# A change to a kernel

A Trainium2 kernel in raw Bass. Each change is traced through the code before it is run; then its result is given, and at the end why.

## The inputs

From the reference program:

~~~python
kernel_name = 'mk_gnn_resnorm_d4_gnn_r64_679e37'
~~~

The reference program's inputs, by name, type and shape:

~~~text
x: float32 [20000, 256]
src: int32 [5000]
dst: int32 [5000]
edge_attr_64: float32 [5000, 64]
L0_gnn_Wq: float32 [256, 256]
L0_gnn_bq: float32 [256]
L0_gnn_Wk: float32 [256, 256]
L0_gnn_bk: float32 [256]
L0_gnn_Wv: float32 [256, 256]
L0_gnn_bv: float32 [256]
L0_gnn_Wskip: float32 [256, 256]
L0_gnn_bskip: float32 [256]
L0_gnn_gamma: float32 [256]
L0_gnn_beta_ln: float32 [256]
L1_gnn_W: float32 [256, 256]
L1_gnn_W_e: float32 [64, 256]
L1_gnn_att_src: float32 [8, 32]
L1_gnn_att_dst: float32 [8, 32]
L1_gnn_att_edge: float32 [8, 32]
L1_gnn_bias: float32 [256]
L1_gnn_gamma: float32 [256]
L1_gnn_beta: float32 [256]
L2_gnn_W_in: float32 [256, 256]
L2_gnn_b_in: float32 [256]
L2_gnn_W_agg: float32 [3, 256, 256]
L2_gnn_W_self: float32 [3, 256, 256]
L2_gnn_b_hid: float32 [3, 256]
L2_gnn_W_out: float32 [256, 256]
L2_gnn_b_out: float32 [256]
L3_gnn_W1: float32 [256, 512]
L3_gnn_b1: float32 [512]
L3_gnn_W2: float32 [512, 512]
L3_gnn_b2: float32 [512]
L3_gnn_W3: float32 [512, 256]
L3_gnn_b3: float32 [256]
~~~

## The kernel

This version passes the check below. Parts that the changes do not touch are left out, as marked.

~~~python
from contextlib import ExitStack
import concourse.bass as bass
from concourse import mybir
F32 = mybir.dt.float32
I32 = mybir.dt.int32
U32 = mybir.dt.uint32
BF16 = mybir.dt.bfloat16
ALU = mybir.AluOpType
ACT = mybir.ActivationFunctionType
AX = mybir.AxisListType
P = 128
R = 125
J = 4
C = R * J
D = 256
DB = D // P
EPS = 1e-5
BIG = 1e30
def rows_of(table, n):
    return table[bass.ds(n * C, C), :].rearrange("(j p) d -> p j d", p=R)
def wide(row, j=J):
    return row.unsqueeze(1).broadcast_to([row.shape[0], j, row.shape[1]])
def wait(e, s, value):
    e.wait_ge(s, value)
    e.nop(nofuse=True)
def transposes(e, K, out, rows, blocks, width=P):
    for k in range(blocks):
        for j in range(J):
            last = e.transpose(out[0:width, k, j * R:(j + 1) * R],
                               rows[:, j, k * width:(k + 1) * width], K["ident"][0:R, 0:R])
    return last
def product_T(e, out, w, m, xT, blocks, first=True, last=True):
    for k in range(blocks):
        mm = e.matmul(out, w[:, k, m * P:(m + 1) * P], xT[:, k, :],
                      start=first and k == 0, stop=last and k == blocks - 1)
    return mm
def product_rows(e, out, w, xT, blocks, aggT=None, ident=None):
    for j in range(J):
        if aggT is None:
            for k in range(blocks):
                mm = e.matmul(out[0:R, j, :], xT[:, k, j * R:(j + 1) * R], w[:, k, :],
                              start=k == 0, stop=k == blocks - 1)
        else:
            for m in range(DB):
                half = out[0:R, j, m * P:(m + 1) * P]
                for k in range(blocks):
                    e.matmul(half, xT[:, k, j * R:(j + 1) * R], w[:, k, m * P:(m + 1) * P],
                             start=k == 0, stop=False)
                mm = e.matmul(half, aggT[:, m, j * R:(j + 1) * R], ident[:, :], start=False, stop=True)
    return mm
def agg_rows(e, out, aggT, ident):
    for j in range(J):
# ... lines 53 to 59 stand in the diff
    wait(e, L["s_stats"], t)
# ... lines 61 to 71 stand in the diff
    e.wait_ge(L["s_vare"], t)
    e.tensor_tensor(L["rstd"][:, :], L["vare"][:, :], K["mhalf"][:, :], ALU.pow).then_inc(L["s_rstd"], 1)
def ln_buffers(sb, sem, name):
    return dict(
        stats=sb(f"{name}_stats", [R, J, 6]), mv=sb(f"{name}_mv", [R, J, 2]),
        vare=sb(f"{name}_vare", [R, J]), rstd=sb(f"{name}_rstd", [R, J]),
        s_stats=sem(f"{name}_s_stats"), s_var=sem(f"{name}_s_var"),
        s_vare=sem(f"{name}_s_vare"), s_rstd=sem(f"{name}_s_rstd"))
def scopes(nc, ctx, name):
    def sb(n, s, d=F32):
        return ctx.enter_context(nc.sbuf_tensor(f"{name}_{n}", s, d))
    def ps(n, s, d=F32):
        return ctx.enter_context(nc.psum_tensor(f"{name}_{n}", s, d))
    sems = []
    def sem(n):
        sems.append(nc.alloc_semaphore(name=f"{name}_{n}"))
        return sems[-1]
    def done():
        if sems:
            nc.clear_and_free_semaphores(sems)
            nc.all_engine_barrier()
    ctx.callback(done)
    return sb, ps, sem
def load_constants(nc, K, A):
    mats = {"Wq": A["L0_gnn_Wq"], "Wk": A["L0_gnn_Wk"], "Wv": A["L0_gnn_Wv"], "Wskip": A["L0_gnn_Wskip"],
            "W": A["L1_gnn_W"], "W_in": A["L2_gnn_W_in"], "W_out": A["L2_gnn_W_out"],
            "W1": A["L3_gnn_W1"], "W2": A["L3_gnn_W2"], "W3": A["L3_gnn_W3"]}
    for l in range(3):
        mats[f"Wagg{l}"] = A["L2_gnn_W_agg"][l]
        mats[f"Wself{l}"] = A["L2_gnn_W_self"][l]
    cols = {"bq": A["L0_gnn_bq"], "bk": A["L0_gnn_bk"], "bv": A["L0_gnn_bv"], "b_in": A["L2_gnn_b_in"],
            "b1": A["L3_gnn_b1"], "b2": A["L3_gnn_b2"]}
    for l in range(3):
        cols[f"b_hid{l}"] = A["L2_gnn_b_hid"][l]
    rows = {"bskip": A["L0_gnn_bskip"], "gamma0": A["L0_gnn_gamma"], "beta0": A["L0_gnn_beta_ln"],
            "bias1": A["L1_gnn_bias"], "gamma1": A["L1_gnn_gamma"], "beta1": A["L1_gnn_beta"],
            "b_out": A["L2_gnn_b_out"], "b3": A["L3_gnn_b3"]}
    sb = K["sb"]
    for n, m in mats.items():
        K[n] = sb(n, [P, m.shape[0] // P, m.shape[1]])
    for n, m in cols.items():
        K[n] = sb(n, [P, m.shape[0] // P])
    for n, m in rows.items():
        K[n] = sb(n, [R, m.shape[0]])
    K["ident"] = sb("ident", [P, P])
    K["mhalf"] = sb("mhalf", [R, J])
    with ExitStack() as ctx:
        sem = scopes(nc, ctx, "const")[2]
        s_w, s_i0, s_i1 = sem("s_w"), sem("s_i0"), sem("s_i1")
        block = ctx.enter_context(nc.Block())
        @block.sync
        def _(e):
            for n, m in mats.items():
                e.dma_start(K[n][:, :, :], m.rearrange("(k p) n -> p k n", p=P)).then_inc(s_w, 16)
            for n, m in cols.items():
                e.dma_start(K[n][:, :], m.rearrange("(k p) -> p k", p=P),
                            allow_slow_non_contiguous=True).then_inc(s_w, 16)
            for n, m in rows.items():
                e.dma_start(K[n][:, :], m.unsqueeze(0).broadcast_to([R, m.shape[0]])).then_inc(s_w, 16)
            e.wait_ge(s_w, 16 * (len(mats) + len(cols) + len(rows)))
        @block.gpsimd
        def _(e):
            e.memset(K["mhalf"][:, :], -0.5)
            e.memset(K["ident"][:, :], 0.0).then_inc(s_i0, 1)
            e.wait_ge(s_i0, 1)
            e.affine_select(out=K["ident"][:, :], in_=K["ident"][:, :], compare_op=ALU.not_equal, fill=1.0,
                            base=0, pattern=[[-1, P]], channel_multiplier=1).then_inc(s_i1, 1)
def dense(nc, K, A, N):
    chunks = N // C
    RING = 2
    with ExitStack() as ctx:
        sb, ps, sem = scopes(nc, ctx, "dense")
        xr, xb, u = sb("xr", [R, J, D]), sb("xb", [R, J, D]), sb("u", [R, J, D])
        v = sb("v", [R, J, D])
        x1, x2, x3 = sb("x1", [R, J, D]), sb("x2", [R, J, D]), sb("x3", [R, J, D])
        t3, o, z = sb("t3", [R, J, D]), sb("o", [R, J, D]), sb("z", [R, J, D])
        xT, x2T, x3T = sb("xT", [P, DB, C]), sb("x2T", [P, DB, C]), sb("x3T", [P, DB, C])
        h = [sb(f"h{i}", [P, DB, C]) for i in range(2)]
        g1, g2 = sb("g1", [P, 2 * DB, C]), sb("g2", [P, 2 * DB, C])
        pF = ps("pF", [P, DB, 512])
        pG = ps("pG", [P, J, D])
        pO = ps("pO", [P, J, D])
# ... lines 154 to 163 stand in the diff
                                                sem("s_x3T"), sem("s_x3Tc"))
        s_z, s_za, s_zr, s_zb, s_out, s_st = (sem("s_z"), sem("s_za"), sem("s_zr"), sem("s_zb"),
                                              sem("s_out"), sem("s_st"))
        s_out0 = sem("s_out0")
        groups = [(K["W_in"], x2T, DB, m, K["b_in"], h[0], False) for m in range(DB)]
        for l in range(3):
            groups += [(K[f"Wself{l}"], h[l % 2], DB, m, K[f"b_hid{l}"], h[(l + 1) % 2], True)
                       for m in range(DB)]
        hL = h[1]
        G2 = len(groups)
        groups += [(K["W1"], x3T, DB, m, K["b1"], g1, True) for m in range(2 * DB)]
        groups += [(K["W2"], g1, 2 * DB, m, K["b2"], g2, True) for m in range(2 * DB)]
        G = len(groups)
        block = ctx.enter_context(nc.Block())
        @block.sync
        def _(e):
            e.dma_start(xr[:], rows_of(A["x"], 0)).then_inc(s_x, 16)
            with e.Fori(0, chunks - 1) as c:
                wait(e, s_t0, c + 1)
                e.dma_start(xr[:], rows_of(A["x"], c + 1)).then_inc(s_x, 16)
                wait(e, s_out, c + 1)
                e.dma_start(rows_of(A["out"], c), o[:]).then_inc(s_st, 16)
            e.wait_ge(s_out, chunks)
            e.dma_start(rows_of(A["out"], chunks - 1), o[:]).then_inc(s_st, 16)
            e.wait_ge(s_st, 16 * chunks + 1)
        def pe_front_x(e, c):
            wait(e, s_x, 16 * c + 16)
            transposes(e, K, pF, xr, DB).then_inc(s_xT, 1)
        def pe_front_skip(e, c):
            wait(e, s_xTc, c + 1)
            product_rows(e, pG, K["Wskip"], xT, DB).then_inc(s_skip, 1)
        def pe_front_x2(e, c):
            wait(e, s_x2, c + 1)
            transposes(e, K, pF, x2, DB).then_inc(s_x2T, 1)
        def pe_group(e, c, g):
            w, xin, nb, m, _, _, _ = groups[g]
            first_of_layer = g == 0 or groups[g - 1][1] is not xin
            wait(e, s_ev, c * G + (RING + g if first_of_layer else g + 1))
            product_T(e, ring[:, g % RING, 0:C], w, m, xin, nb).then_inc(s_mm, 1)
        def pe_back_1(e, c):
            wait(e, s_x2Tc, c + 1)
            for g in range(G2):
                pe_group(e, c, g)
            wait(e, s_ev, c * G + G2 + RING)
            product_rows(e, pO, K["W_out"], hL, DB).then_inc(s_o, 1)
        def pe_back_2(e, c):
            wait(e, s_x3, c + 1)
            transposes(e, K, pF, x3, DB).then_inc(s_x3T, 1)
            wait(e, s_x3Tc, c + 1)
            for g in range(G2, G):
                pe_group(e, c, g)
            wait(e, s_ev, c * G + G + RING)
            product_rows(e, pO, K["W3"], g2, 2 * DB).then_inc(s_z, 1)
        @block.tensor
        def _(e):
            pe_front_x(e, 0)
# ... lines 220 to 228 stand in the diff
            pe_back_2(e, chunks - 1)
        def act_evac(e, c, g):
            _, _, _, m, bias, out, relu = groups[g]
            e.wait_ge(s_mm, c * G + g + 1)
            e.activation(out[:, m, :], ring[:, g % RING, 0:C], ACT.Relu if relu else ACT.Identity,
                         bias=bias[:, m:m + 1]).then_inc(s_ev, 1)
        def act_front_x(e, c):
            e.wait_ge(s_xT, c + 1)
            e.activation(xT[:, :, :], pF[:, :, 0:C], ACT.Copy).then_inc(s_xTc, 1)
        def act_gelu(e, c):
            e.wait_ge(s_u, c + 1)
            e.activation(v[:, :, :], u[:, :, :], ACT.Gelu).then_inc(s_g, 1)
        def act_front_x2(e, c):
            e.wait_ge(s_x2T, c + 1)
            e.activation(x2T[:, :, :], pF[:, :, 0:C], ACT.Copy).then_inc(s_x2Tc, 1)
        @block.scalar
        def _(e):
            e.sem_inc(s_ev, RING)
            act_front_x(e, 0)
            act_gelu(e, 0)
            act_front_x2(e, 0)
            def act_back_1(c):
                for g in range(G2):
                    act_evac(e, c, g)
            def act_back_2(c):
                e.wait_ge(s_x3T, c + 1)
                e.activation(x3T[:, :, :], pF[:, :, 0:C], ACT.Copy).then_inc(s_x3Tc, 1)
                for g in range(G2, G):
                    act_evac(e, c, g)
            def act_final(c):
# ... lines 259 to 267 stand in the diff
            act_back_1(chunks - 1)
            act_back_2(chunks - 1)
            act_final(chunks - 1)
        def dve_front_u(e, c):
# ... lines 272 to 287 stand in the diff
            e.tensor_tensor(t3[:, :, :], pO[0:R, :, :], wide(K["b_out"][:, :]), ALU.add).then_inc(s_oa, 1)
            e.wait_ge(s_oa, c + 1)
            e.tensor_tensor(t3[:, :, :], t3[:, :, :], x2[:, :, :], ALU.add).then_inc(s_ob, 1)
            e.wait_ge(s_ob, c + 1)
            ln_vector(e, K, LB, 2 * c + 1, t3, x3).then_inc(s_x3, 1)
        def dve_back_2(e, c):
            e.drain()
            e.wait_ge(s_z, c + 1)
            e.tensor_tensor(z[:, :, :], pO[0:R, :, :], wide(K["b3"][:, :]), ALU.add).then_inc(s_za, 1)
            e.wait_ge(s_zr, c + 1)
            e.tensor_tensor(t3[:, :, :], z[:, :, :], x3[:, :, :], ALU.add).then_inc(s_zb, 1)
            e.wait_ge(s_zb, c + 1)
            ln_vector(e, K, LB, 2 * c + 2, t3, z).then_inc(s_out0, 1)
# ... lines 301 to 346 stand in the diff
            ln_pool(e, K, LB, 2 * (chunks - 1) + 2)
            pool_out(chunks - 1)
TILES = 40
U = 8
FAR = 1 << 17
def column_loop(e, K, body):
    with e.Fori(0, TILES // U) as i:
        body(i)
def rank_edges(nc, K, A, name, key, table):
    E = key.shape[0]
    with ExitStack() as ctx:
        sb, ps, sem = scopes(nc, ctx, name)
        keyI, keyF = sb("keyI", [R, E], I32), sb("keyF", [R, E])
        count, before = sb("count", [R, 2 * E]), sb("before", [R, 2 * E], BF16)
        less = sb("less", [R, E], BF16)
        srcC, dstC, keyC = sb("srcC", [R, TILES], I32), sb("dstC", [R, TILES], I32), sb("keyC", [R, TILES])
        rank, rankU = sb("rank", [R, TILES]), sb("rankU", [R, TILES], U32)
        pay = sb("pay", [R, TILES, 4], I32)
        idx8, pay8 = sb("idx8", [R, U], U32), sb("pay8", [R, U, 4], I32)
        s_ld, s_count, s_pos, s_rank, s_c8, s_sc = (sem("s_ld"), sem("s_count"), sem("s_pos"),
                                                    sem("s_rank"), sem("s_c8"), sem("s_sc"))
        block = ctx.enter_context(nc.Block())
        @block.sync
        def _(e):
            e.dma_start(keyI[:], key.unsqueeze(0).broadcast_to([R, E])).then_inc(s_ld, 16)
            for c, a in ((srcC, A["src"]), (dstC, A["dst"])):
                e.dma_start(c[:], a.rearrange("(t p) -> p t", p=R), allow_slow_non_contiguous=True)\
                    .then_inc(s_ld, 16)
        @block.vector
        def _(e):
            e.wait_ge(s_ld, 48)
            e.tensor_copy(keyF[:], keyI[:])
            e.tensor_copy(keyC[:], (srcC if key is A["src"] else dstC)[:])
            e.wait_ge(s_pos, 1)
            e.tensor_copy(pay[:, :, 0], srcC[:])
            e.tensor_copy(pay[:, :, 1], dstC[:])
            e.wait_ge(s_count, 1)
            e.tensor_scalar(before[:], count[:], float(E), 0.5, ALU.is_lt, ALU.mult)
            e.drain()
            with e.Fori(0, TILES) as t:
                e.scalar_tensor_tensor(out=less[:], in0=keyF[:], scalar=keyC[:, bass.ds(t, 1)],
                                       in1=before[:, bass.ds(t * (-R) + E, E)], op0=ALU.subtract,
                                       op1=ALU.is_lt, accum_out=rank[:, bass.ds(t, 1)])
                e.drain()
            e.tensor_copy(rankU[:], rank[:]).then_inc(s_rank, 1)
        @block.gpsimd
        def _(e):
            e.memset(pay[:], 0)
            e.drain()
            e.iota(pay[:, :, 2], pattern=[[R, TILES]], base=0, channel_multiplier=1).then_inc(s_pos, 1)
            e.iota(count[:], pattern=[[1, 2 * E]], base=0, channel_multiplier=-1,
                   allow_small_or_imprecise_dtypes=True).then_inc(s_count, 1)
            e.wait_ge(s_rank, 1)
            def body(i):
                e.tensor_copy(idx8[:], rankU[:, bass.ds(i * U, U)])
                e.tensor_copy(pay8[:], pay[:, bass.ds(i * U, U), :]).then_inc(s_c8, 1)
                wait(e, s_c8, i + 1)
                for k in range(U):
                    e.indirect_dma_start(table, bass.IndirectOffsetOnAxis(ap=idx8[:, k:k + 1], axis=0),
                                         pay8[:, k, :], None).then_inc(s_sc, 16)
                wait(e, s_sc, i * (16 * U) + 16 * U)
            column_loop(e, K, body)
def load_sorted(nc, K, A, S):
    with ExitStack() as ctx:
        sb, ps, sem = scopes(nc, ctx, "sorted")
        rows = [sb(f"rows{i}", [R, TILES, 4], I32) for i in range(2)]
        keyT = [sb(f"keyT{i}", [TILES, R]) for i in range(2)]
        pk = ps("pk", [P, 2, 512])
        zero = sb("zero", [R, 4 * K["N"] // R])
        s_ld, s_col, s_T, s_Tc, s_st, s_z, s_ord = (sem("s_ld"), sem("s_col"), sem("s_T"), sem("s_Tc"),
                                                    sem("s_st"), sem("s_z"), sem("s_ord"))
        block = ctx.enter_context(nc.Block())
        @block.sync
        def _(e):
            for i in range(2):
                e.dma_start(rows[i][:], S["edges"][i].rearrange("(t p) w -> p t w", p=R)).then_inc(s_ld, 16)
            e.wait_ge(s_z, 1)
            e.dma_start(S["nodes"].rearrange("(p a) w -> p (a w)", p=R), zero[:]).then_inc(s_st, 16)
            e.wait_ge(s_Tc, 1)
            for i in range(2):
# ... lines 427 to 451 left out
        sb, ps, sem = scopes(nc, ctx, name)
# ... lines 453 to 465 left out
def node_maps(nc, K, A, S):
    E, N = K["E"], K["N"]
    with ExitStack() as ctx:
        sb, ps, sem = scopes(nc, ctx, "maps")
# ... lines 470 to 493 left out
        def _(e):
# ... lines 495 to 497 left out
            for i in range(2):
                if i:
                    e.wait_ge(s_c, 1)
                e.tensor_tensor_scan(cnt[:], seg[i][:, 0:E], one[:, 0:1].broadcast_to([P, E]), 0.0,
                                     ALU.mult, ALU.add).then_inc(s_cnt, 1)
            e.wait_ge(s_c, 2)
            e.wait_ge(s_pos, 1)
            for i in range(2):
# ... lines 506 to 509 left out
                e.tensor_scalar(atF[:], (K["dstF"][0] if i == 0 else K["srcF"][1])[:], 2.0, float(i),
                                ALU.mult, ALU.add)
                e.drain()
                e.scalar_tensor_tensor(out=atF[:], in0=same[i][:], scalar=float(FAR), in1=atF[:],
                                       op0=ALU.mult, op1=ALU.add)
# ... lines 515 to 519 left out
            def map1(n, out):
                a, b = info[n][:, :, 0], info[n][:, :, 2]
                e.tensor_tensor(tmp[0][:], a, b, ALU.subtract)
                e.tensor_scalar(tmp[1][:], a, 0.0, None, ALU.is_gt)
                e.drain()
                e.scalar_tensor_tensor(out=tmp[2][:], in0=tmp[0][:], scalar=-float(E), in1=tmp[1][:],
                                       op0=ALU.add, op1=ALU.mult)
# ... lines 527 to 532 left out
            def map2(n, out):
                a, b = info[n][:, :, 0], info[n][:, :, 2]
                e.tensor_tensor(tmp[0][:], b, a, ALU.subtract)
                e.tensor_scalar(tmp[1][:], b, 0.0, None, ALU.is_gt)
                e.drain()
                e.scalar_tensor_tensor(out=tmp[2][:], in0=tmp[0][:], scalar=float(E), in1=tmp[1][:],
                                       op0=ALU.add, op1=ALU.mult)
# ... lines 540 to 551 left out
            e.scalar_tensor_tensor(out=tmp[0][:], in0=same[0][:], scalar=float(FAR), in1=K["dstF"][0][:],
                                   op0=ALU.mult, op1=ALU.add)
# ... lines 554 to 558 left out
            e.scalar_tensor_tensor(out=tmp[3][:], in0=tmp[2][:], scalar=float(FAR), in1=K["srcF"][1][:],
                                   op0=ALU.mult, op1=ALU.add)
# ... lines 561 to 566 left out
            e.tensor_tensor(K["norm3"][:], tmp[2][:], tmp[3][:], ALU.mult)
            e.tensor_tensor(K["self3"][:], tmp[3][:], tmp[3][:], ALU.mult)
# ... lines 569 to 614 left out
def att_weights(nc, K, A):
    with ExitStack() as ctx:
        sb, ps, sem = scopes(nc, ctx, "att")
        We = sb("We", [64, D])
        att = {n: sb(n, [P, D]) for n in ("src", "dst", "edge")}
# ... lines 620 to 622 left out
        drams = {"src": A["L1_gnn_att_src"], "dst": A["L1_gnn_att_dst"], "edge": A["L1_gnn_att_edge"]}
# ... lines 624 to 630 left out
        def _(e):
            e.wait_ge(s_ld, 64)
            for n, out in (("src", K["WAs"]), ("dst", K["WAd"])):
                e.drain()
                e.tensor_tensor(prod[:], K["W"][:, :, :], att[n][:].unsqueeze(1).broadcast_to([P, DB, D]), ALU.mult)
# ... lines 636 to 638 left out
            e.tensor_tensor(prod[0:64, 0, :], We[:], att["edge"][0:64, :], ALU.mult)
# ... lines 640 to 660 left out
def edge_scan(e, seg, n, src, agg, carry, blocks):
    for k in range(blocks):
        e.tensor_tensor_scan(agg[:, k, :], seg[:, bass.ds(n * C, C)], src[:, k, 0:C], carry[:, k:k + 1],
                             ALU.mult, ALU.add)
    e.drain()
    return e.tensor_copy(carry[:, 0:blocks], agg[:, :, C - 1])
def times_columns(e, rows, col, n, width):
    return e.tensor_tensor(rows[:], rows[:], col[:, bass.ds(n * J, J)].unsqueeze(2).broadcast_to([R, J, width]),
                           ALU.mult)
def scores0(nc, K, A, S, alpha):
    with ExitStack() as ctx:
        sb, ps, sem = scopes(nc, ctx, "sc0")
# ... lines 673 to 730 left out
        def _(e):
            with e.Fori(0, n_chunks) as n:
                e.wait_ge(s_q, n + 1)
                for m in range(DB):
                    v = e.scalar_tensor_tensor(out=prod[:, m, :], in0=p[3][:, m, 0:C], scalar=K["bk"][:, m:m + 1],
                                               in1=qT[:, m, :], op0=ALU.add, op1=ALU.mult)
                v.then_inc(s_pr, 1)
                e.wait_ge(s_al, n + 1)
                e.tensor_scalar(alpha[0:4, bass.ds(n * C, C)], p[1][0:4, 0, 0:C], 0.125, None, ALU.mult)\
# ... lines 740 to 742 left out
        sb, ps, sem = scopes(nc, ctx, "sc1")
# ... lines 744 to 801 left out
def softmax(nc, K, name, H, seg, alpha, adst):
    E = K["E"]
    with ExitStack() as ctx:
        sb, ps, sem = scopes(nc, ctx, name)
# ... lines 806 to 812 left out
        def _(e):
            e.tensor_scalar(fr, sg, 1.0, BIG, ALU.subtract, ALU.mult)
            if adst is not None:
                ad = adst[0:H, :]
                e.tensor_tensor(mm, sg[:, 1:E + 1], ad, ALU.mult)
                e.drain()
                e.tensor_tensor(mm, ad, mm, ALU.subtract)
                e.drain()
                e.tensor_tensor_scan(ad[:, ::-1], sg[:, E:0:-1], mm[:, ::-1], 0.0, ALU.mult, ALU.add)
# ... lines 822 to 824 left out
                e.scalar_tensor_tensor(out=al, in0=al, scalar=0.2, in1=al, op0=ALU.mult, op1=ALU.max)
# ... lines 826 to 830 left out
            e.tensor_tensor(al, al, mm, ALU.subtract).then_inc(s_sub, 1)
            e.wait_ge(s_exp, 1)
            e.tensor_tensor_scan(mm, sg[:, 0:E], al, 0.0, ALU.mult, ALU.add)
# ... lines 834 to 840 left out
            e.tensor_tensor(al, al, mm, ALU.mult)
# ... lines 842 to 845 left out
def layer0_rows(nc, K, A, S, seg, attn):
    with ExitStack() as ctx:
        sb, ps, sem = scopes(nc, ctx, "l0")
        ow, xb, u, v, x1 = (sb(n, [R, J, D]) for n in ("ow", "xb", "u", "v", "x1"))
# ... lines 850 to 853 left out
        L = ln_buffers(sb, sem, "l0")
        s_go, s_idx, s_row, s_lin, s_T, s_Tc, s_ex, s_ag, s_r, s_u, s_g, s_n, s_xb, s_ga, s_t, s_x1, s_st = (
            sem(n) for n in ("s_go", "s_idx", "s_row", "s_lin", "s_T", "s_Tc", "s_ex", "s_ag", "s_r", "s_u",
                             "s_g", "s_n", "s_xb", "s_ga", "s_t", "s_x1", "s_st"))
# ... lines 858 to 861 left out
        def _(e):
            for base, msg in parts:
                with e.Fori(base, base + half) as n:
# ... lines 865 to 867 left out
                    wait(e, s_x1, n + 1)
                    e.dma_start(rows_of(S["X1"], n), x1[:]).then_inc(s_st, 16)
                    wait(e, s_st, n * 16 + 16)
        @block.gpsimd
        def _(e):
            for base, msg in parts:
                with e.Fori(base, base + half) as n:
# ... lines 875 to 877 left out
                    e.tensor_tensor(xb[:], ow[:], wide(K["beta0"][:, :]), ALU.add).then_inc(s_xb, 1)
                    ln_pool(e, K, L, 2 * n + 1)
                    e.wait_ge(s_n, n + 1)
                    e.tensor_tensor(u[:], u[:], wide(K["gamma0"][:, :]), ALU.mult).then_inc(s_ga, 1)
                    e.wait_ge(s_xb, n + 1)
                    e.wait_ge(s_ga, n + 1)
                    e.tensor_tensor(u[:], u[:], xb[:], ALU.add).then_inc(s_t, 1)
                    ln_pool(e, K, L, 2 * n + 2)
# ... lines 886 to 902 left out
        def _(e):
            with e.Fori(0, 2 * half) as n:
                e.wait_ge(s_T, n + 1)
                e.activation(owT[:], pT[:, :, 0:C], ACT.Copy).then_inc(s_Tc, 1)
                e.wait_ge(s_u, n + 1)
                e.activation(v[:], u[:], ACT.Gelu).then_inc(s_g, 1)
        @block.vector
        def _(e):
            e.memset(carry[:], 0.0)
            e.drain()
            for base, msg in parts:
                with e.Fori(base, base + half) as n:
                    if msg:
                        wait(e, s_ex, n + 1)
                        e.wait_ge(s_lin, n * 16 + 16)
                        e.tensor_tensor(vT[:], vT[:], pE[:, :, 0:C], ALU.mult)
# ... lines 919 to 921 left out
                    e.tensor_tensor(u[:], pR[0:R, :, :], wide(K["bskip"][:, :]), ALU.add).then_inc(s_u, 1)
                    e.wait_ge(s_g, n + 1)
                    ln_vector(e, K, L, 2 * n + 1, v, u).then_inc(s_n, 1)
                    e.wait_ge(s_t, n + 1)
                    ln_vector(e, K, L, 2 * n + 2, u, x1).then_inc(s_x1, 1)
                    e.drain()
def layer1_rows(nc, K, A, S, seg, attn):
    with ExitStack() as ctx:
        sb, ps, sem = scopes(nc, ctx, "l1")
        x1, xb, u, v, x2, h = (sb(n, [R, J, D]) for n in ("x1", "xb", "u", "v", "x2", "h"))
# ... lines 932 to 935 left out
        L = ln_buffers(sb, sem, "l1")
        s_b, s_lin, s_ex, s_ag, s_r, s_y, s_ya, s_xb, s_n, s_ga, s_t, s_x2, s_T, s_Tc, s_h, s_hc, s_st = (
            sem(n) for n in ("s_b", "s_lin", "s_ex", "s_ag", "s_r", "s_y", "s_ya", "s_xb", "s_n", "s_ga",
                             "s_t", "s_x2", "s_T", "s_Tc", "s_h", "s_hc", "s_st"))
# ... lines 940 to 944 left out
        def _(e):
            e.dma_start(b_in[:], A["L2_gnn_b_in"].unsqueeze(0).broadcast_to([R, D])).then_inc(s_b, 16)
            for base, msg in parts:
                with e.Fori(base, base + half) as n:
                    e.dma_start(x1[:], rows_of(S["X1"], n)).then_inc(s_lin, 16)
                    if msg:
                        e.dma_start(vT[:], S["V"][bass.ds(n, 1)].rearrange("o p k c -> p (o k) c")).then_inc(s_v, 16)
                    wait(e, s_x2, n + 1)
                    e.dma_start(rows_of(S["X2"], n), x2[:]).then_inc(s_st, 16)
# ... lines 954 to 957 left out
        def _(e):
            for base, msg in parts:
                with e.Fori(base, base + half) as n:
                    wait(e, s_lin, n * 16 + 16)
                    e.tensor_tensor(u[:], x1[:], wide(K["bias1"][:, :]), ALU.add).then_inc(s_y, 1)
                    e.tensor_tensor(xb[:], x1[:], wide(K["beta1"][:, :]), ALU.add).then_inc(s_xb, 1)
                    ln_pool(e, K, L, 2 * n + 1)
                    e.wait_ge(s_n, n + 1)
                    e.tensor_tensor(v[:], v[:], wide(K["gamma1"][:, :]), ALU.mult).then_inc(s_ga, 1)
                    e.wait_ge(s_xb, n + 1)
                    e.wait_ge(s_ga, n + 1)
                    e.tensor_tensor(v[:], v[:], xb[:], ALU.add).then_inc(s_t, 1)
                    ln_pool(e, K, L, 2 * n + 2)
        @block.tensor
        def _(e):
            for base, msg in parts:
                with e.Fori(base, base + half) as n:
# ... lines 975 to 982 left out
                    e.wait_ge(s_x2, n + 1)
                    transposes(e, K, pT, x2, DB).then_inc(s_T, 1)
# ... lines 985 to 992 left out
        def _(e):
# ... lines 994 to 996 left out
            for base, msg in parts:
                with e.Fori(base, base + half) as n:
                    if msg:
                        wait(e, s_ex, n + 1)
                        e.wait_ge(s_v, n * 16 + 16)
                        e.tensor_tensor(vT[:], vT[:], pE[:, :, 0:C], ALU.mult)
# ... lines 1003 to 1005 left out
                        e.wait_ge(s_y, n + 1)
                        e.tensor_tensor(u[:], u[:], pR[0:R, :, :], ALU.add)
                        e.drain()
                    else:
                        wait(e, s_y, n + 1)
                    ln_vector(e, K, L, 2 * n + 1, u, v).then_inc(s_n, 1)
                    e.wait_ge(s_t, n + 1)
                    ln_vector(e, K, L, 2 * n + 2, v, x2).then_inc(s_x2, 1)
                    e.wait_ge(s_h, n + 1)
                    e.tensor_tensor(h[:], pR[0:R, :, :], wide(b_in[:, :]), ALU.add).then_inc(s_hc, 1)
                    e.drain()
def layer2_rows(nc, K, A, S, seg, l):
    tail = l == 2
    with ExitStack() as ctx:
        sb, ps, sem = scopes(nc, ctx, f"l2{l}")
        ow, ms, h, x2, u, x3 = (sb(n, [R, J, D]) for n in ("ow", "ms", "h", "x2", "u", "x3"))
# ... lines 1022 to 1027 left out
        L = ln_buffers(sb, sem, "l2")
        s_b, s_go, s_idx, s_own, s_x2, s_msg, s_w, s_T, s_M, s_Tc, s_ag, s_r, s_b1, s_h, s_hT, s_hTc, s_o, s_x3, s_st = (
            sem(n) for n in ("s_b", "s_go", "s_idx", "s_own", "s_x2", "s_msg", "s_w", "s_T", "s_M", "s_Tc",
# ... lines 1031 to 1037 left out
        def _(e):
            e.dma_start(bias[:], A["L2_gnn_b_hid"][l].unsqueeze(0).broadcast_to([R, D])).then_inc(s_b, 16)
            for base, msg in parts:
                with e.Fori(base, base + half) as n:
# ... lines 1042 to 1044 left out
                    if tail and not msg:
                        e.dma_start(x2[:], rows_of(S["X2"], n)).then_inc(s_x2, 16)
# ... lines 1047 to 1054 left out
        def _(e):
            for base, msg in parts:
                with e.Fori(base, base + half) as n:
                    wait(e, s_go, n + 1)
                    if msg:
# ... lines 1060 to 1064 left out
                        if tail:
                            gather(e, S["X2"], K["ownB"], idxb[2], x2, m, s_idx, m * g + 2, s_x2G)
                    if tail:
                        ln_pool(e, K, L, n + 1)
# ... lines 1069 to 1107 left out
        def _(e):
# ... lines 1109 to 1111 left out
            for base, msg in parts:
                with e.Fori(base, base + half) as n:
# ... lines 1114 to 1120 left out
                    e.tensor_tensor(u[:], pR[0:R, :, :], wide(bias[:, :]), ALU.add).then_inc(s_b1, 1)
                    if tail:
                        wait(e, s_o, n + 1)
                        e.tensor_tensor(u[:], pR2[0:R, :, :], wide(K["b_out"][:, :]), ALU.add)
                        e.drain()
                        rows_there(e, n, base, msg, s_x2, s_x2G)
                        e.tensor_tensor(u[:], u[:], x2[:], ALU.add)
                        e.drain()
                        ln_vector(e, K, L, n + 1, u, x3).then_inc(s_x3, 1)
                    e.drain()
def layer3_rows(nc, K, A, S, seg, l):
    with ExitStack() as ctx:
        sb, ps, sem = scopes(nc, ctx, f"l3{l}")
# ... lines 1134 to 1148 left out
        L = ln_buffers(sb, sem, "l3")
        s_b, s_go, s_idx, s_own, s_x3, s_msg, s_w, s_T, s_M, s_ag, s_tT, s_r, s_b1, s_g, s_gT, s_gTc, s_z, s_zc, s_st, s_out = (
            sem(n) for n in ("s_b", "s_go", "s_idx", "s_own", "s_x3", "s_msg", "s_w", "s_T", "s_M", "s_ag",
                             "s_tT", "s_r", "s_b1", "s_g", "s_gT", "s_gTc", "s_z", "s_zc", "s_st", "s_out"))
# ... lines 1153 to 1155 left out
        src = [S["X3"], S["G"], S["Z"]][l]
        vec = [A["L3_gnn_b1"], A["L3_gnn_b2"], A["L3_gnn_b3"]][l]
        G = 16 * J
# ... lines 1159 to 1171 left out
        def _(e):
            e.dma_start(bias[:], vec.unsqueeze(0).broadcast_to([R, vec.shape[0]])).then_inc(s_b, 16)
            for base, msg in parts:
                with e.Fori(base, base + half) as n:
                    e.sem_inc(s_go, 1)
                    if not (msg and l == 0):
                        e.dma_start(ow[:], rows_of(src, n)).then_inc(s_own, 16)
                    if l == 2 and not msg:
                        e.dma_start(x3[:], rows_of(S["X3"], n)).then_inc(s_x3, 16)
                    if l == 0:
                        wait(e, s_g, n + 1)
# ... lines 1183 to 1191 left out
        def _(e):
            for base, msg in parts:
                with e.Fori(base, base + half) as n:
                    wait(e, s_go, n + 1)
                    if l < 2 and msg:
                        g_ = 1 + (l == 0)
                        gather(e, src, K["m2s"] if l == 0 else K["m1s"], idxb[0], ms, n, s_idx, n * g_ + 1, s_msg)
                        if l == 0:
                            gather(e, src, K["ownA"], idxb[1], ow, n, s_idx, n * g_ + 2, s_ownG)
                    if l == 2:
                        if msg:
                            gather(e, src, K["m1s"], idxb[0], ms, n, s_idx, 3 * n + 1, s_msg)
# ... lines 1204 to 1209 left out
                        ln_pool(e, K, L, n + 1)
# ... lines 1211 to 1216 left out
        def _(e):
            for base, msg in parts:
                with e.Fori(base, base + half) as n:
# ... lines 1220 to 1239 left out
                    if l == 1:
                        e.wait_ge(s_g, n + 1)
# ... lines 1242 to 1245 left out
        def _(e):
            with e.Fori(0, 2 * half) as n:
                e.wait_ge(s_b1, n + 1)
                e.activation(g[:], u[:], ACT.Relu).then_inc(s_g, 1)
# ... lines 1250 to 1254 left out
        def _(e):
# ... lines 1256 to 1258 left out
            for base, msg in parts:
                with e.Fori(base, base + half) as n:
# ... lines 1261 to 1279 left out
                    else:
# ... lines 1281 to 1286 left out
                        e.tensor_tensor(u[:], ow[:], wide(bias[:, :]), ALU.add).then_inc(s_b1, 1)
                        wait(e, s_g, n + 1)
# ... lines 1289 to 1291 left out
                        ln_vector(e, K, L, n + 1, u, z).then_inc(s_out, 1)
                    e.drain()
def build(nc, A):
    K = {}
    N, _ = A["x"].shape
    E = A["src"].shape[0]
# ... lines 1298 to 1300 left out
    S = dict(
# ... lines 1302 to 1307 left out
        G=scratch("G", [2 * E, 2 * D]), Z=scratch("Z", [2 * E, D]))
    with ExitStack() as ctx:
# ... lines 1310 to 1322 left out
        rank_edges(nc, K, A, "rank0", A["dst"], S["edges"][0])
        rank_edges(nc, K, A, "rank1", A["src"], S["edges"][1])
# ... lines 1325 to 1349 left out
_INS = ['x', 'src', 'dst', 'edge_attr_64', 'L0_gnn_Wq', 'L0_gnn_bq', 'L0_gnn_Wk', 'L0_gnn_bk', 'L0_gnn_Wv',
# ... lines 1351 to 1371 left out
~~~

## The check

Each version is built for the chip and then run in the instruction-level simulator with its race detector on. The run must end, and the outputs must be finite and agree with the reference within bounds. A version can fail by a data race, a semaphore race, a deadlock, NaN or inf, wrong values, a read of memory that it has not written, or a refusal by the build. The simulator fills memory that was never written with NaN and refuses most reads of bytes that still belong to an earlier tile.

## Change 1, to the kernel above

~~~diff
--- before.py
+++ after.py
@@ -53,7 +53,7 @@
         for k in range(DB):
             mm = e.transpose(out[0:R, j, k * P:(k + 1) * P], aggT[:, k, j * R:(j + 1) * R], ident[:, :])
     return mm
-def ln_vector(e, K, L, t, src, dst):
+def ln_stats(e, L, t, src):
     for j in range(J):
         ins = e.bn_stats(L["stats"][:, j, :], src[:, j, :])
     ins.then_inc(L["s_stats"], 1)
@@ -61,11 +61,26 @@
     for j in range(J):
         ins = e.bn_aggr(L["mv"][:, j, :], L["stats"][:, j, :])
     ins.then_inc(L["s_var"], 1)
+def ln_scale(e, L, t, src, dst):
     e.wait_ge(L["s_rstd"], t)
     for j in range(J):
         ins = e.tensor_scalar(dst[:, j, :], src[:, j, :], L["mv"][:, j, 0:1], L["rstd"][:, j:j + 1],
                               ALU.subtract, ALU.mult)
     return ins
+def ln_affine(e, L, t, src, gamma, plus, dst):
+    wait(e, L["s_var"], t)
+    for j in range(J):
+        e.scalar_tensor_tensor(out=dst[:, j, :], in0=src[:, j, :], scalar=L["mv"][:, j, 0:1], in1=gamma[:, :],
+                               op0=ALU.subtract, op1=ALU.mult)
+    e.drain()
+    e.wait_ge(L["s_rstd"], t)
+    for j in range(J):
+        ins = e.scalar_tensor_tensor(out=dst[:, j, :], in0=dst[:, j, :], scalar=L["rstd"][:, j:j + 1],
+                                     in1=plus[:, j, :], op0=ALU.mult, op1=ALU.add)
+    return ins
+def ln_vector(e, K, L, t, src, dst):
+    ln_stats(e, L, t, src)
+    return ln_scale(e, L, t, src, dst)
 def ln_pool(e, K, L, t):
     wait(e, L["s_var"], t)
     e.tensor_scalar(L["vare"][:, :], L["mv"][:, :, 1], EPS, None, ALU.add).then_inc(L["s_vare"], 1)
@@ -154,10 +169,8 @@
         ring = ps("ring", [P, RING, 512])
         LF, LB = ln_buffers(sb, sem, "front"), ln_buffers(sb, sem, "back")
         s_x, s_xT, s_xTc, s_skip = sem("s_x"), sem("s_xT"), sem("s_xTc"), sem("s_skip")
-        s_u, s_g, s_n0, s_xb0, s_ga0, s_t0 = (sem("s_u"), sem("s_g"), sem("s_n0"), sem("s_xb0"),
-                                              sem("s_ga0"), sem("s_t0"))
-        s_x1, s_y, s_xb1, s_n1, s_ga1, s_t1 = (sem("s_x1"), sem("s_y"), sem("s_xb1"), sem("s_n1"),
-                                               sem("s_ga1"), sem("s_t1"))
+        s_u, s_g, s_xb0, s_t0 = sem("s_u"), sem("s_g"), sem("s_xb0"), sem("s_t0")
+        s_x1, s_y, s_xb1, s_t1 = sem("s_x1"), sem("s_y"), sem("s_xb1"), sem("s_t1")
         s_x2, s_x2T, s_x2Tc = sem("s_x2"), sem("s_x2T"), sem("s_x2Tc")
         s_mm, s_ev = sem("s_mm"), sem("s_ev")
         s_o, s_oa, s_ob, s_x3, s_x3T, s_x3Tc = (sem("s_o"), sem("s_oa"), sem("s_ob"), sem("s_x3"),
@@ -220,9 +233,10 @@
             pe_front_skip(e, 0)
             pe_front_x2(e, 0)
             with e.Fori(0, chunks - 1) as c:
-                pe_back_1(e, c)
+                e.wait_ge(s_x2Tc, c + 1)
                 pe_front_x(e, c + 1)
                 pe_front_skip(e, c + 1)
+                pe_back_1(e, c)
                 pe_back_2(e, c)
                 pe_front_x2(e, c + 1)
             pe_back_1(e, chunks - 1)
@@ -259,9 +273,9 @@
                 e.wait_ge(s_za, c + 1)
                 e.activation(z[:, :, :], z[:, :, :], ACT.Relu).then_inc(s_zr, 1)
             with e.Fori(0, chunks - 1) as c:
-                act_back_1(c)
                 act_front_x(e, c + 1)
                 act_gelu(e, c + 1)
+                act_back_1(c)
                 act_back_2(c)
                 act_final(c)
                 act_front_x2(e, c + 1)
@@ -272,16 +286,22 @@
             e.drain()
             e.wait_ge(s_skip, c + 1)
             e.tensor_tensor(u[:, :, :], pG[0:R, :, :], wide(K["bskip"][:, :]), ALU.add).then_inc(s_u, 1)
-        def dve_front(e, c):
-            e.drain()
+        def dve_front_1(e, c):
             e.wait_ge(s_g, c + 1)
-            ln_vector(e, K, LF, 4 * c + 1, v, u).then_inc(s_n0, 1)
+            ln_stats(e, LF, 4 * c + 1, v)
+            wait(e, s_xb0, c + 1)
+            ln_affine(e, LF, 4 * c + 1, v, K["gamma0"], xb, u).then_inc(s_t0, 1)
             e.wait_ge(s_t0, c + 1)
             ln_vector(e, K, LF, 4 * c + 2, u, x1).then_inc(s_x1, 1)
+        def dve_front_2(e, c):
+            e.wait_ge(s_x1, c + 1)
+            e.tensor_tensor(v[:, :, :], x1[:, :, :], wide(K["bias1"][:, :]), ALU.add).then_inc(s_y, 1)
             e.wait_ge(s_y, c + 1)
-            ln_vector(e, K, LF, 4 * c + 3, u, v).then_inc(s_n1, 1)
+            ln_stats(e, LF, 4 * c + 3, v)
+            wait(e, s_xb1, c + 1)
+            ln_affine(e, LF, 4 * c + 3, v, K["gamma1"], xb, u).then_inc(s_t1, 1)
             e.wait_ge(s_t1, c + 1)
-            ln_vector(e, K, LF, 4 * c + 4, v, x2).then_inc(s_x2, 1)
+            ln_vector(e, K, LF, 4 * c + 4, u, x2).then_inc(s_x2, 1)
         def dve_back_1(e, c):
             e.drain()
             e.wait_ge(s_o, c + 1)
@@ -301,46 +321,40 @@
         @block.vector
         def _(e):
             dve_front_u(e, 0)
-            dve_front(e, 0)
+            dve_front_1(e, 0)
+            dve_front_2(e, 0)
             with e.Fori(0, chunks - 1) as c:
+                dve_front_u(e, c + 1)
+                dve_front_1(e, c + 1)
                 dve_back_1(e, c)
-                dve_front_u(e, c + 1)
-                dve_front(e, c + 1)
+                dve_front_2(e, c + 1)
                 dve_back_2(e, c)
             dve_back_1(e, chunks - 1)
             dve_back_2(e, chunks - 1)
         @block.gpsimd
         def _(e):
             e.sem_inc(s_st, 1)
-            def pool_front(c):
+            def pool_front_1(c):
                 e.drain()
                 e.wait_ge(s_x, 16 * c + 16)
                 e.tensor_tensor(xb[:, :, :], xr[:, :, :], wide(K["beta0"][:, :]), ALU.add).then_inc(s_xb0, 1)
                 ln_pool(e, K, LF, 4 * c + 1)
-                e.wait_ge(s_n0, c + 1)
-                e.tensor_tensor(u[:, :, :], u[:, :, :], wide(K["gamma0"][:, :]), ALU.mult).then_inc(s_ga0, 1)
-                e.wait_ge(s_ga0, c + 1)
-                e.wait_ge(s_xb0, c + 1)
-                e.tensor_tensor(u[:, :, :], u[:, :, :], xb[:, :, :], ALU.add).then_inc(s_t0, 1)
                 ln_pool(e, K, LF, 4 * c + 2)
+            def pool_front_2(c):
                 e.wait_ge(s_x1, c + 1)
-                e.tensor_tensor(u[:, :, :], x1[:, :, :], wide(K["bias1"][:, :]), ALU.add).then_inc(s_y, 1)
                 e.tensor_tensor(xb[:, :, :], x1[:, :, :], wide(K["beta1"][:, :]), ALU.add).then_inc(s_xb1, 1)
                 ln_pool(e, K, LF, 4 * c + 3)
-                e.wait_ge(s_n1, c + 1)
-                e.tensor_tensor(v[:, :, :], v[:, :, :], wide(K["gamma1"][:, :]), ALU.mult).then_inc(s_ga1, 1)
-                e.wait_ge(s_ga1, c + 1)
-                e.wait_ge(s_xb1, c + 1)
-                e.tensor_tensor(v[:, :, :], v[:, :, :], xb[:, :, :], ALU.add).then_inc(s_t1, 1)
                 ln_pool(e, K, LF, 4 * c + 4)
             def pool_out(c):
                 e.wait_ge(s_out0, c + 1)
                 wait(e, s_st, 16 * c + 1)
                 e.tensor_copy(o[:, :, :], z[:, :, :]).then_inc(s_out, 1)
-            pool_front(0)
+            pool_front_1(0)
+            pool_front_2(0)
             with e.Fori(0, chunks - 1) as c:
+                pool_front_1(c + 1)
                 ln_pool(e, K, LB, 2 * c + 1)
-                pool_front(c + 1)
+                pool_front_2(c + 1)
                 ln_pool(e, K, LB, 2 * c + 2)
                 pool_out(c)
             ln_pool(e, K, LB, 2 * (chunks - 1) + 1)
~~~

### Trace

1. Hunks in order.
 - `ln_vector` is split into `ln_stats` and `ln_scale`. `ln_affine` is new, and `ln_vector` is rebuilt from the two halves.
 - Semaphores `s_n0`, `s_ga0`, `s_n1`, `s_ga1` go.
 - PE loop: an added wait on `s_x2Tc`, then `pe_front_x` and `pe_front_skip` of c+1 move ahead of `pe_back_1(c)` (pF, pG, xr, xT).
 - ACT loop: `act_front_x` and `act_gelu` of c+1 move ahead of `act_back_1(c)`.
 - DVE: front split into `dve_front_1` and `dve_front_2`, which now make the affine steps and `x1 + bias1` (u, v, x1, x2, xb).
 - DVE loop order: u, front_1, back_1, front_2, back_2.
 - Pool: keeps only xb and `ln_pool`, in matching order.

2. Formula. Before: `u = LN(v)`, `u *= gamma0`, `u += xb`. Now `(v - mean) * gamma`, then `* rstd + plus`. This is the same value up to rounding. For layer 1, `v = x1 + bias1`, result u, then `ln_vector(..., u, x2)`; formerly u fed v and v fed x2. The buffer roles are swapped consistently.

3. Operands of `scalar_tensor_tensor`: in0 `[R, D]`, scalar `[R, 1]` fp32, in1 `gamma[:, :]` of `[R, D]`, or `plus[:, j, :]`. All lie in SBUF and start at partition 0, so the two-input quadrant hazard in the Trainium skill's VectorE page does not arise. GpSimd touches no PSUM. No new buffer is allocated, so space does not grow.

4. Same-engine hazards in `ln_affine`. Does the second product read dst stale? `e.drain()` stands between the two loops. Is mv ready for the first? `wait(e, L["s_var"], t)` stands before it. Is rstd ready? `e.wait_ge(L["s_rstd"], t)`. The last j carries `s_t0`, and the wait on it precedes `bn_stats` of u. The earlier j finish in order on that FIFO engine.

5. Stats buffers across t, chunk 0: t = 1, 2, 3, 4; chunk 1: 5, 6, 7, 8. `bn_stats` for t=2 overwrites stats after `s_var`=1 was awaited. `bn_aggr` t=2 overwrites mv: DVE readers ended by `s_t0`, and the Pool reader ended by `s_rstd`=1. t=3 overwrites mv after `s_x1`. t=5 follows the drain in `dve_front_u(1)`, and DVE had awaited `s_rstd`=4. Pool rewrites rstd for t+1 only after `s_var` t+1, which DVE issues after the old readers have completed by the same waits. Counts agree with Pool's calls 4c+1 through 4c+4.

6. u and ACT. `dve_front_u(c+1)` begins with a drain, so `ln_scale` at 4c+4 has finished reading u. Gelu reads u after `s_u`; `ln_affine` overwrites u after `s_g`. In front_2, u is overwritten after `s_x1`, by which time its reader is done.

7. v. Could the earlier `act_gelu(c+1)` overwrite v while chunk c still uses it? It waits `s_u` c+2, whose producer follows a DVE drain after `dve_front_2(c)`. Next, front_2(c+1) overwrites v after front_1's readers, which are closed by `s_t0`. `dve_back_1(c)` between them uses t3, pO, x2, x3 and LB only.

8. xb. Pool writes x+beta0 for chunk 1 after `ln_pool` t=4. That call waited `s_var`=4, which comes after DVE awaited `s_t1`=1, so the DVE read of xb ended. The second write, x1+beta1, waits `s_x1`, issued after `s_t0`. DVE waits `s_xb0` or `s_xb1` before each use. Values run 1, 2, up to chunks, one increment per chunk.

9. xr. SP reloads after `wait(e, s_t0, c + 1)`, and `s_t0` now comes from DVE. Is Pool's read of xr finished? DVE awaited `s_xb0` c+1 first. PE's read is finished too: `s_xT` leads through `s_xTc`, `s_skip`, `s_u`, `s_g` to `s_t0`. Only one load is in flight on `s_x`.

10. x1: overwritten by front_1(c+1). Its readers were Pool's xb (awaited through `s_xb1`) and DVE's `s_y` instruction (awaited). x2: front_2(c+1) overwrites it after `dve_back_1(c)` awaited `s_ob`. PE's transposes of x2 for chunk c precede `s_o` c+1 on PE, which back_1 awaited.

11. pF. PE loop entry for c=0: the old order had the whole of back_1 first, including its `s_x2Tc` wait. The moved `pe_front_x(1)` would otherwise overwrite what ACT copies to x2T; the added `e.wait_ge(s_x2Tc, c + 1)` covers that. After it, `pe_front_skip` waits `s_xTc`, so the x3 transposes in back_2 find pF already read. `s_x3Tc` protects `pe_front_x2`.

12. pG: skip(c+1) writes after `s_x2Tc` c+1, which implies `dve_front_u(c)` read it. xT: ACT rewrites after `s_xT` c+2, behind skip(c) in PE order. pO: is `W_out` of chunk c ordered after the `b3` read of chunk c-1? ACT's `act_final(c-1)` waits `s_za`, then runs `act_front_x2(c)`, whose `s_x2Tc` PE awaits. That order is kept.

13. z and o: `pool_out(c-1)` reads z; the drain in `pool_front_1(c+1)` precedes the LB `ln_pool` whose `s_rstd` DVE needs before z is written again. t3 is guarded by the drains in both back functions.

14. Deadlock, trip c=0. PE does front_x(1) and skip(1), needing ACT's front_x(1), its first item. DVE u(1) gives `s_u`, and ACT gelu(1) gives `s_g`. DVE front_1(1) needs Pool t=5 and 6, Pool's first items. PE back_1(0) pairs with ACT back_1(0) and gives `s_o`. DVE back_1 needs LB 1, Pool's next. PE back_2 proceeds on `s_x3`; DVE front_2(1) needs t=7 and 8, next on Pool. DVE back_2 needs `s_z`, `s_zr` and LB 2. PE front_x2(1) needs `s_x2`=2, ACT its `s_x2T`.
 A middle trip additionally needs xr of c+1, loaded after `s_out` c, which the previous trip's `pool_out` gave. The last trip, c = chunks-2, leaves back_1 and back_2 of chunks-1 in every engine in agreement. There is no cycle.

15. Semaphores. The removed names have no remaining printed use. `s_t0` has a single incrementer (DVE); SP's wait c+1 cannot be overrun, since chunk c+1 needs the load issued after it. `s_x1` c+2 cannot precede Pool's wait for c+1, since DVE awaits `s_xb1`. `s_ev` counting per group is unchanged.

16. Weighing. No fault was found. The riskiest new access is PE's early write of pF, closed by the added `s_x2Tc` wait; next is xb read by DVE, closed by `wait(e, s_xb0, c + 1)` and `wait(e, s_xb1, c + 1)`. The forecast is that the version passes.

Verdict before the run: it passes the check (chance of passing: 90 in 100).

### Result

The version passed the check.

## Why change 1 passed

A near version failed with a data race:

~~~text
PsumBankConflict: PSUM bank conflict (core 0): Activation READ(dense_pF) and the earlier PE WRITE(dense_pF) both use PSUM bank 0, partitions 0-31, and nothing orders them: the earlier instruction is PE instruction #190 and engine Activation is only synchronized with PE instructions through #186.
Prior Instruction I-1295 :  PE Matmult out=[dt.float32@dense_pF_set+375:[[1024, 128], [1, 125]]] in=[dt.float32@k_ident_set:[[128, 125], [1, 125]], dt.float32@dense_xr_set+768:[[1024, 125], [1, 128]]] start_tensor_calc=True stop_tensor_calc=True is_transpose=True tile_size=(128, 128) tile_position=(0, 0) 
[cut]
~~~

From that version to this one:

~~~diff
--- before.py
+++ after.py
@@ -234,4 +234,5 @@
             pe_front_x2(e, 0)
             with e.Fori(0, chunks - 1) as c:
+                e.wait_ge(s_x2Tc, c + 1)
                 pe_front_x(e, c + 1)
                 pe_front_skip(e, c + 1)
~~~

The easiest place to break is pF, which PE fills for x, x2 and x3 and ACT empties. The change puts `pe_front_x(e, c + 1)` directly after `pe_front_x2`, with no other PE work between. ACT's `act_front_x2` may then still be copying pF into x2T when the transposes of the next xr begin. The added `e.wait_ge(s_x2Tc, c + 1)` holds PE until that copy has completed. In the earlier kernel `pe_back_1`, with `wait(e, s_x2Tc, c + 1)` at its top, stood first and gave the same order.

The near version differs only by that line. Its message names PE #190, a transpose of `dense_xr` into `dense_pF`, and an Activation read of pF synchronized only through #186. The message does not print the read's output, but it is the copy in `act_front_x2`: ACT's next read of pF, in `act_front_x`, first waits on `s_xT`, which only the last of the moved transposes gives.

The rule comes from the message and the Trainium skill's PSUM page: two engines must not touch one bank and quadrant at once. The code orders the other uses: each moved transpose is followed by a wait on `s_xTc`, and xb, u and v pass between engines through `s_xb0`, `s_xb1`, `s_u` and `s_g`.

On a chip. No chip run of this version is shown, and a pass in the simulator leaves that open.

The trace in hindsight. The forecast was right. Step 11 decided it: it names pF, the early `pe_front_x(1)` and the added wait, exactly the line whose absence fails. Rechecked against the code: `ln_pool` counts 4c+1 to 4c+4, `s_t0` and `s_x1` increments, and the engine orders in step 14. The run also settles, for the simulator, the xb, x1 and pO orders of steps 8, 10 and 12. No step rested on left-out lines.

To carry over. When a producer's next fill of a shared PSUM buffer is moved ahead of a block that began with a wait, check that the wait for the last reader of that buffer moves ahead with it.
